# A change to a kernel

A Trainium2 kernel in raw Bass. Each change is traced through the code before it is run; then its result is given, and at the end why.

## The kernel

This version passes the check below. Parts that the changes do not touch are left out, as marked.

~~~python
import math
from contextlib import ExitStack
import concourse.bass as bass
from concourse import mybir
F32 = mybir.dt.float32
F32R = mybir.dt.float32r
ALU = mybir.AluOpType
ACT = mybir.ActivationFunctionType
AX = mybir.AxisListType.X
P = 128
D = 128
BATCH = 4
SEQ = 1024
TPB = SEQ // P
TILES = BATCH * TPB
HALF = 512
# ... lines 17 to 45 left out
class Norm:
    def __init__(self, sb, shared, rows, calls, ways=1):
# ... lines 48 to 51 left out
        self.before = shared.norms
# ... lines 53 to 62 left out
    def square(self, act, dst, n, call, way=0):
        act.wait_ge(self.centred, self.before + call + 1)
# ... lines 65 to 67 left out
    def variance(self, dve, chain, n, call, way=0, gain=1.0, add=EPS):
        dve.wait_ge(self.squared, self.before + call + 1)
        chain.link(dve.tensor_reduce(self.sums[way][:, 0:n], self.sq[way][:, 0:n * D].rearrange("p (n d) -> p n d", d=D), AX, ALU.add))
        dve.tensor_scalar(self.var[way][:, 0:n], self.sums[way][:, 0:n], gain / D, add, ALU.mult, ALU.add).then_inc(self.var_ready, 1)
    def root(self, act, n, call, way=0):
        act.wait_ge(self.var_ready, self.before + call + 1)
        act.activation(self.std[way][:, 0:n], self.var[way][:, 0:n], ACT.Sqrt).then_inc(self.std_ready, 1)
    def scale(self, dve, chain, dst, n, call, way=0):
        sums, mean, var, std, rstd = (t[way][:, 0:n] for t in (self.sums, self.mean, self.var, self.std, self.rstd))
        dve.wait_ge(self.std_ready, self.before + call + 1)
# ... lines 78 to 84 left out
def sigmoid_attention(nc, X, ident, w, folded, shared):
    with ExitStack() as ctx:
        sb = lambda name, shape, dt=F32: ctx.enter_context(nc.sbuf_tensor("a_" + name, shape, dt))
        bank = lambda name: ctx.enter_context(nc.psum_tensor("a_" + name, [P, HALF], F32))
        sem = lambda name: ctx.enter_context(nc.semaphore("a_" + name))
# ... lines 90 to 101 left out
        AT = sb("AT", [P, 3, HALF])
        oT = sb("oT", [P, SEQ])
# ... lines 104 to 107 left out
        acc = [bank(f"acc{i}") for i in range(2)]
# ... lines 109 to 115 left out
        evac = sem("evac")
# ... lines 117 to 121 left out
        pv_done = sem("pv_done")
        o_ready = sem("o_ready")
        proj_done = sem("proj_done")
        proj_taken = sem("proj_taken")
        with nc.allow_non_contiguous_dma("small vectors, once"), nc.Block() as block:
# ... lines 127 to 140 left out
            def _(pe):
                def turn_tokens(b):
                    pe.wait_ge(hn_ready, b + 1)
                    for g in range(2):
                        for j in range(4):
                            last = pe.transpose(ring[g][:, j * P:(j + 1) * P], hn[:, 4 * g + j, :], ident[:])
                        last.then_inc(turned, 1)
                def project(b, j):
                    if j < 2:
                        pe.wait_ge(evac, 6 * b + 2)
# ... lines 151 to 154 left out
                def turn_qk(b, g):
                    if g == 0:
                        pe.wait_ge(qk_ready, b + 1)
                    if g >= 2:
                        pe.wait_ge(evac, 6 * b + g + 1)
                    for j in range(4):
                        last = pe.transpose(ring[g % 2][:, j * P:(j + 1) * P], qkv[b % 2][:, 4 * (g % 2) + j, g // 2, :], ident[:])
                    last.then_inc(turned, 1)
                def scores(b, u):
# ... lines 164 to 166 left out
                    pe.matmul(score[u % 2][:], qkT[b % 2][:, 1, t * P:(t + 1) * P], qkT[b % 2][:, 0, h * HALF:(h + 1) * HALF],
# ... lines 168 to 178 left out
                for i in range(4):
                    last = pe.transpose(ring[0][:, i * P:(i + 1) * P], wnat[:, i, :], ident[:])
                last.then_inc(w_turned, 1)
# ... lines 182 to 184 left out
                for b in range(BATCH):
                    pe.wait_ge(evac, 6 * b + 6)
                    scores(b, 0)
                    for u in range(2 * TPB):
# ... lines 189 to 199 left out
                        pe.matmul(acc[h][:], qkv[b % 2][:, t, 2, :], AT[:, u % 3, :], start=t == 0, stop=t == TPB - 1).then_inc(pv_done, 1)
                    pe.wait_ge(fold.bias_ready, 2 * b + 2)
                    for h in range(2):
                        pe.wait_ge(o_ready, 2 * b + h + 1)
                        for j in range(4):
                            last = pe.matmul(proj[h][:, j * D:(j + 1) * D], oT[:, (4 * h + j) * P:(4 * h + j + 1) * P],
                                             wT[:, 3, :], start=True, stop=True)
                        last.then_inc(proj_done, 1)
            @block.scalar
            def _(act):
                def copy_tokens(b):
                    for g in range(2):
                        act.wait_ge(turned, 6 * b + g + 1)
                        act.activation(hT[:, g * HALF:(g + 1) * HALF], ring[g][:], ACT.Copy).then_inc(evac, 1)
                def copy_qk(b, g):
                    act.wait_ge(turned, 6 * b + 3 + g)
                    act.activation(qkT[b % 2][:, g // 2, (g % 2) * HALF:(g % 2 + 1) * HALF], ring[g % 2][:], ACT.Copy).then_inc(evac, 1)
# ... lines 217 to 235 left out
                for b in range(BATCH):
                    clear.act(act, b)
                    for u in range(2 * TPB):
                        act.wait_ge(scored, 16 * b + u + 1)
                        if u >= 3:
                            act.wait_ge(pv_done, 16 * b + u - 2)
# ... lines 242 to 245 left out
                    for h in range(2):
                        act.wait_ge(pv_done, 16 * b + 15 + h)
                        act.activation(oT[:, h * HALF:(h + 1) * HALF], acc[h][:], ACT.Copy).then_inc(o_ready, 1)
# ... lines 249 to 298 left out
EXPERTS = 8
HIDDEN = 512
HC = HIDDEN // P
# ... lines 302 to 326 left out
class Fold:
# ... lines 328 to 366 left out
    def tensor(self, pe, e, bank):
# ... lines 368 to 370 left out
        for a in range(2):
            for c in range(HC):
                last = pe.matmul(bank[:, a * HC + c:a * HC + c + 1], self.wbuf[e % 2][:, a, c * P:(c + 1) * P],
                                 self.eb[:, e:e + 1], start=True, stop=True)
        last.then_inc(self.made, 1)
# ... lines 376 to 391 left out
        sb = lambda name, shape, dt=F32: ctx.enter_context(nc.sbuf_tensor(tag + name, shape, dt))
# ... lines 393 to 395 left out
def sort_tokens(nc, X, ident, w, slots, gates, blocks, sorted_rows, shared, tag):
    E8 = EXPERTS
    HT = 2 * TPB
    with ExitStack() as ctx:
        sb = lambda name, shape, dt=F32: ctx.enter_context(nc.sbuf_tensor(tag + name, shape, dt))
        bank = lambda name: ctx.enter_context(nc.psum_tensor(tag + name, [P, HALF], F32))
        sem = lambda name: ctx.enter_context(nc.semaphore(tag + name))
# ... lines 403 to 410 left out
        before = sb("before", [P, P])
# ... lines 412 to 436 left out
        turn = [bank(f"turn{i}") for i in range(4)]
        lg = [bank(f"lg{i}") for i in range(2)]
        within, totals = bank("within"), bank("totals")
        (loaded, normed, gained, xf_ready, turned, evac, routed, consts, picked_ready, counted, gap_ready, exp_ready,
         slots_ready, moved) = (sem(n) for n in ("loaded", "normed", "gained", "xf_ready", "turned", "evac", "routed", "consts",
# ... lines 442 to 444 left out
        with nc.Block() as block:
# ... lines 446 to 451 left out
            def _(pool):
                pool.memset(tri[:], 1.0).then_inc(consts, 1)
                pool.memset(before[:], 1.0).then_inc(consts, 1)
# ... lines 455 to 458 left out
                pool.affine_select(out=before[:], in_=before[:], compare_op=ALU.is_gt, fill=0.0, base=0,
# ... lines 460 to 489 left out
            def _(pe):
                pe.wait_ge(loaded, 48)
                for b in range(BATCH):
                    way = b % 2
                    pe.wait_ge(xf_ready, b + 1)
                    for g in range(2):
                        for t in range(4):
                            last = pe.transpose(turn[2 * way + g][:, t * P:(t + 1) * P], xn[way][:, 4 * g + t, :], ident[:])
                        last.then_inc(turned, 1)
                    pe.wait_ge(evac, 2 * b + 2)
                    for t in range(TPB):
                        last = pe.matmul(lg[way][:, t * EXPERTS:(t + 1) * EXPERTS], xfT[way][:, t * P:(t + 1) * P], rw[:], start=True, stop=True)
                    last.then_inc(routed, 1)
                    if way:
# ... lines 504 to 508 left out
                        pe.matmul(within[:, 0:HT * E8], before[:], flat, start=True, stop=True)
                        pe.matmul(totals[:, 0:HT * E8], ones[:], flat, start=True, stop=True).then_inc(counted, 1)
            @block.scalar
            def _(act):
                for j in range(BATCH // 2):
# ... lines 514 to 517 left out
                    for way in range(2):
                        b = 2 * j + way
                        for g in range(2):
                            act.wait_ge(turned, 2 * b + g + 1)
                            act.activation(xfT[way][:, g * HALF:(g + 1) * HALF], turn[2 * way + g][:], ACT.Copy).then_inc(evac, 1)
# ... lines 523 to 607 left out
def run_experts(nc, ident, w, folded, blocks, shared, tag):
    QB = ROWS // P
    TURN_AT = 0
    with ExitStack() as ctx:
        sb = lambda name, shape, dt=F32: ctx.enter_context(nc.sbuf_tensor(tag + name, shape, dt))
        bank = lambda name: ctx.enter_context(nc.psum_tensor(tag + name, [P, HALF], F32))
        sem = lambda name: ctx.enter_context(nc.semaphore(tag + name))
        both = lambda name, shape: [sb(f"{name}{i}", shape) for i in range(2)]
# ... lines 616 to 626 left out
        turn = bank("turn")
        p1 = [bank(f"p1{i}") for i in range(2)]
        p2 = [bank(f"p2{i}") for i in range(2)]
        py = [bank(f"py{i}") for i in range(2)]
# ... lines 631 to 643 left out
        with nc.Block() as block:
            @block.sync
            def _(sp):
# ... lines 647 to 657 left out
                def step(j, t, par):
                    known = isinstance(t, int)
# ... lines 660 to 687 left out
            def _(pe):
                def up(t, par, c):
                    n = HC * t + c
                    if not (isinstance(n, int) and n < 2):
# ... lines 692 to 694 left out
                def down(j, t, par, q):
                    if q == 0:
                        pe.wait_ge(down_loaded[par], 32 * (j + 1))
                        pe.wait_ge(hT_ready, HC * (t + 1))
                        if not (isinstance(t, int) and t < 2):
                            pe.wait_ge(y_ready, t - 1)
                    for c in range(HC):
                        last = pe.matmul(py[par][:, q * D:(q + 1) * D], hT[par][:, c, q * P:(q + 1) * P], wo[par][:, c, :],
                                         start=c == 0, stop=c == HC - 1)
                    if q == QB - 1:
                        last.then_inc(down_done, 1)
                def turn_rows(j, t, par):
                    pe.wait_ge(z_loaded[par], 16 * (j + 1))
                    for q in range(QB):
                        last = pe.transpose(turn[:, q * P:(q + 1) * P], z[par][:, q, :], ident[:])
                    last.then_inc(turned, 1)
                def step(j, t, par):
                    pe.wait_ge(up_loaded[par], 32 * (j + 1))
                    pe.wait_ge(zT_ready, t + 1)
                    for c in range(HC):
                        up(t, par, c)
                        if c == 0 and not (isinstance(t, int) and t < 2):
                            down(j - 1, t - 2, par, QB - 1)
                        if c > 0 and not (isinstance(t, int) and t == 0):
# ... lines 719 to 727 left out
            def _(act):
                def tokens(t, par):
                    act.wait_ge(turned, t + 1)
                    act.activation(zT[par][:], turn[:], ACT.Copy).then_inc(zT_ready, 1)
# ... lines 732 to 740 left out
            def _(dve):
                chain = Chain(dve, shared)
                def finish(j, t, par):
                    dve.wait_ge(down_done, t + 1)
                    if not isinstance(t, int) or t >= 2:
# ... lines 746 to 755 left out
                def step(j, t, par):
                    for c in range(HC):
                        if c < HC - 1:
                            clip_x2(j, t, par, c + 1)
                        elif not (isinstance(t, int) and t == BLOCKS - 1):
                            clip_x2(j + par, t + 1, 1 - par, 0)
                        product(t, par, c)
                        if c == 1 and not (isinstance(t, int) and t < 2):
                            finish(j - 1, t - 2, par)
                def product(t, par, c):
# ... lines 766 to 770 left out
                    if not (isinstance(t, int) and t < 2) and c == 0:
# ... lines 772 to 784 left out
                for t in (BLOCKS - 2, BLOCKS - 1):
                    finish(t // 2, t, t % 2)
# ... lines 787 to 813 left out
def combine_and_store(nc, X, choices, folded, out):
    with ExitStack() as ctx:
        sb = lambda name, shape, dt=F32: ctx.enter_context(nc.sbuf_tensor("c_" + name, shape, dt))
        sem = lambda name: ctx.enter_context(nc.semaphore("c_" + name))
# ... lines 818 to 835 left out
HD = 64
# ... lines 837 to 839 left out
QT = 2
GT = 2 * QT
GPP = TPB // QT
LAG = 3
BIG = 3.0e38
def head_inputs(nc, X, ident, hT_dram, choices, folded, shared, tag):
    with ExitStack() as ctx:
        sb = lambda name, shape, dt=F32: ctx.enter_context(nc.sbuf_tensor(tag + name, shape, dt))
        sem = lambda name: ctx.enter_context(nc.semaphore(tag + name))
        combine = Combine(sb, sem, choices, folded)
        norm = Norm(sb, shared, TPB, BATCH, ways=2)
        hn = [sb(f"hn{i}", [P, TPB, D]) for i in range(2)]
        hT = [sb(f"hT{i}", [P, SEQ]) for i in range(2)]
        ring = [ctx.enter_context(nc.psum_tensor(f"{tag}ring{i}", [P, HALF], F32)) for i in range(4)]
        hn_ready, turned, evac, stored0, stored1 = (sem(n) for n in ("hn_ready", "turned", "evac", "stored0", "stored1"))
        stored = (stored0, stored1)
        with nc.Block() as block:
            @block.gpsimd
            def _(pool):
                combine.pool(pool)
            @block.vector
            def _(dve):
                chain = Chain(dve, shared)
                turns = TPB // combine.PER
                for b in range(BATCH + 1):
                    for turn in range(turns):
                        if b < BATCH:
                            combine.vector(dve, X, b * turns + turn)
                        n, way = b - 1, (b - 1) % 2
                        if n >= 0 and turn == 0:
                            dve.wait_ge(combine.added, 2 * TPB * (n + 1))
                            if n >= 2:
                                dve.wait_ge(evac, 2 * (n - 1))
                                dve.wait_ge(stored[way], 16 * (n // 2))
                            norm.centre(dve, chain, X[:, n * TPB:(n + 1) * TPB, :], hn[way][:], TPB, n, way)
                        if n >= 0 and turn == 1:
                            norm.variance(dve, chain, TPB, n, way)
                        if n >= 0 and turn == 2:
                            norm.scale(dve, chain, hn[way][:], TPB, n, way).then_inc(hn_ready, 1)
                chain.close()
            @block.scalar
            def _(act):
                for n in range(BATCH):
                    way = n % 2
                    norm.square(act, hn[way][:], TPB, n, way)
                    norm.root(act, TPB, n, way)
                    for g in range(2):
                        act.wait_ge(turned, 2 * n + g + 1)
                        act.activation(hT[way][:, g * HALF:(g + 1) * HALF], ring[2 * way + g][:], ACT.Copy).then_inc(evac, 1)
            @block.tensor
            def _(pe):
                for n in range(BATCH):
                    way = n % 2
                    pe.wait_ge(hn_ready, n + 1)
                    for g in range(2):
                        for t in range(4):
                            last = pe.transpose(ring[2 * way + g][:, t * P:(t + 1) * P], hn[way][:, 4 * g + t, :], ident[:])
                        last.then_inc(turned, 1)
            @block.sync
            def _(sp):
                for n in range(BATCH):
                    sp.wait_ge(evac, 2 * (n + 1))
                    sp.dma_start(hT_dram[:, n * SEQ:(n + 1) * SEQ], hT[n % 2][:]).then_inc(stored[n % 2], 16)
                for way in range(2):
                    sp.wait_ge(stored[way], 16 * (BATCH // 2))
def block_softmax_attention(nc, X, ident, w, choices, folded, shared):
    hT_dram = nc.dram_tensor("b_hT", [D, BATCH * SEQ], F32, kind="Internal").ap()
    head_inputs(nc, X, ident, hT_dram, choices, folded, shared, "bh_")
    with ExitStack() as ctx:
        sb = lambda name, shape, dt=F32: ctx.enter_context(nc.sbuf_tensor("b_" + name, shape, dt))
        psum = lambda name, cols: ctx.enter_context(nc.psum_tensor("b_" + name, [P, cols], F32))
        sem = lambda name: ctx.enter_context(nc.semaphore("b_" + name))
        hb = [sb(f"hb{i}", [P, SEQ]) for i in range(2)]
        wqkv = [sb(f"wqkv{i}", [P, 3, P]) for i in range(2)]
        QS = [[sb(f"QS{i}{h}", [P, SEQ], F32R) for h in range(2)] for i in range(2)]
        KH = [[sb(f"KH{i}{h}", [P, SEQ], F32R) for h in range(2)] for i in range(2)]
        KL = [[sb(f"KL{i}{h}", [P, SEQ], F32R) for h in range(2)] for i in range(2)]
        V = [sb(f"V{i}", [P, TPB, P]) for i in range(2)]
        parts = {"q": (sb("q_high", [P, SEQ], F32R), sb("q_low", [P, SEQ], F32R)),
                 "k": (sb("k_high", [P, SEQ], F32R), sb("k_low", [P, SEQ], F32R))}
        wo = sb("wo", [P, HEADS // 2, D])
        prob = [[sb(f"prob{i}{t}", [P, SEQ]) for t in range(GT)] for i in range(4)]
        bmax = [sb(f"bmax{i}", [P, GT, NB]) for i in range(2)]
        bsum = [sb(f"bsum{i}", [P, GT, NB]) for i in range(2)]
        neg_m = [sb(f"neg_m{i}", [P, GT]) for i in range(2)]
        run_max = sb("run_max", [P, GT, NB])
        run_sum = sb("run_sum", [P, GT, NB])
        drop = sb("drop", [P, GT, NB])
        rise = sb("rise", [P, GT, NB])
        inv_l = sb("inv_l", [P, GT, NB])
        weight = [sb(f"weight{i}", [P, GT, NB]) for i in range(2)]
# ... lines 931 to 937 stand in the diff
        acc = psum("acc", HALF)
        misc = psum("misc", HALF)
        names = ("wo_loaded", "loaded", "scored", "max_ready", "prob_ready", "sum_ready", "drop_ready", "rise_ready",
                 "weight_ready", "scaled", "turned", "evac", "pv_done", "o_ready", "wo_done", "wo_taken",
                 "qk_made", "high_ready", "qk_taken", "q_dealt", "k_dealt", "v_made", "v_taken")
        s = {n: sem(n) for n in names}
        (wo_loaded, loaded, scored, max_ready, prob_ready, sum_ready, drop_ready, rise_ready,
         weight_ready, scaled, turned, evac, pv_done, o_ready, wo_done, wo_taken,
         qk_made, high_ready, qk_taken, q_dealt, k_dealt, v_made, v_taken) = (s[n] for n in names)
        flat = lambda t: t[:].rearrange("p t n -> p (t n)")
        Wq, Wk, Wv, Wo = (w["L0_attn_b_" + n] for n in ("Wq", "Wk", "Wv", "Wo"))
        def slots(eng, slot):
            for r in range(8):
                slot(0, r, True, r >= LAG)
            with eng.Fori(1, PAIRS // 2) as j:
                for r in range(8):
                    slot(j, r, True, True)
            for r in range(LAG + 1):
                slot(PAIRS // 2, r, False, r < LAG)
        groups = 4 * PAIRS
        def projected(j, r, k, scores):
            if k >= 2 and scores:
                rr, n = r, k - 2
            else:
                return None
            i, par = 2 * j + rr // GPP + 1, (rr // GPP + 1) % 2
            return {0: None, 1: ("qk", i, par, n), 2: ("qk", i, par, 2 + n), 3: ("v", i, par, n)}[rr % GPP]
        with nc.Block() as block:
            @block.sync
            def _(sp):
                raw = lambda ap: ap.bitcast(F32)
                sp.dma_start(wo[:], Wo.rearrange("(c p) d -> p c d", p=P)).then_inc(wo_loaded, 16)
                def places(i):
                    b, hp = (i % PAIRS) // (HEADS // 2), i % (HEADS // 2)
                    return (b * SEQ, hp * P) if isinstance(i, int) else (sp.snap(b * SEQ), sp.snap(hp * P))
                def load(par, token, column):
                    sp.dma_start(hb[par][:], hT_dram[:, bass.ds(token, SEQ)]).then_inc(loaded, 16)
                    for a, W in enumerate((Wq, Wk, Wv)):
                        sp.dma_start(wqkv[par][:, a, :], W[:, bass.ds(column, P)]).then_inc(loaded, 16)
                def deal(kind, par):
                    high, low = parts[kind]
                    for h in range(2):
                        mine = slice(h * HD, (h + 1) * HD)
                        if kind == "q":
                            sp.dma_start(raw(QS[par][h][0:HD, :]), raw(high[mine, :])).then_inc(q_dealt, 16)
                            sp.dma_start(raw(QS[par][h][HD:P, :]), raw(low[mine, :])).then_inc(q_dealt, 16)
                        else:
                            for part, dst in ((high, KH), (low, KL)):
                                sp.dma_start(raw(dst[par][h][0:HD, :]), raw(part[mine, :])).then_inc(k_dealt, 16)
                                sp.dma_start(raw(dst[par][h][HD:P, :]), raw(part[mine, :])).then_inc(k_dealt, 16)
                load(0, *places(0))
                sp.wait_ge(qk_taken, 2)
                deal("q", 0)
                sp.wait_ge(qk_taken, 4)
                deal("k", 0)
                def pair(i, c):
                    par, at = (c + 1) % 2, places(i + 1)
                    fixed = lambda v: v if isinstance(v, int) else sp.snap(v)
                    v_before, q_parts, k_parts = (fixed(v) for v in (2 * i, 4 * i + 6, 4 * i + 8))
                    if c == 1 or not isinstance(i, int):
                        sp.wait_ge(v_made, v_before)
                    load(par, *at)
                    sp.wait_ge(qk_taken, q_parts)
                    deal("q", par)
                    sp.wait_ge(qk_taken, k_parts)
                    deal("k", par)
                for c in range(2):
                    pair(c, c)
                with sp.Fori(1, PAIRS // 2) as j:
                    for c in range(2):
                        pair(2 * j + c, c)
                sp.wait_ge(q_dealt, 64 * (PAIRS + 1))
                sp.wait_ge(k_dealt, 128 * (PAIRS + 1))
            @block.tensor
            def _(pe):
                last_use = [None]
                def misc_free():
                    if last_use[0]:
                        pe.wait_ge(*last_use[0])
                def qk_proj(i, par, u):
                    kind, h = u // 2, u % 2
                    misc_free()
                    if u == 0:
                        pe.wait_ge(loaded, 64 * (i + 1))
                    pe.matmul(misc[:], wqkv[par][:, kind, :], hb[par][:, h * HALF:(h + 1) * HALF],
                              start=True, stop=True).then_inc(qk_made, 1)
                    last_use[0] = (qk_taken, 4 * i + u + 1)
                def v_proj(i, par, h):
                    misc_free()
                    for t in range(4):
                        last = pe.matmul(misc[:, t * P:(t + 1) * P], hb[par][:, (4 * h + t) * P:(4 * h + t + 1) * P],
                                         wqkv[par][:, 2, :], start=True, stop=True)
                    last.then_inc(v_made, 1)
                    last_use[0] = (v_taken, 2 * i + h + 1)
                def pv(g, r, kp):
                    par = (r // GPP) % 2
                    pe.wait_ge(evac, 8 * g + 2 * kp + 2)
                    if kp == 0:
                        if not (isinstance(g, int) and g == 0):
                            pe.wait_ge(o_ready, g)
                        pe.wait_ge(v_taken, 2 * (g // GPP) + 2)
                    for kk in range(2):
# ... lines 1040 to 1046 stand in the diff
                    sl, par = 8 * j + r, r // GPP
                    g, gr = sl - LAG, (r - LAG) % 8
                    before = not (isinstance(sl, int) and sl <= LAG)
                    for k in range(GT):
                        if scores:
                            h, q = k // QT, (r % GPP) * QT + k % QT
                            if k == 0:
                                i = 2 * j + par
                                pe.wait_ge(q_dealt, 64 * (i + 1))
                                pe.wait_ge(k_dealt, 128 * (i + 1))
                            if not (isinstance(sl, int) and sl == 0 and k < 2):
                                pe.wait_ge(prob_ready, 4 * sl + k - 1)
                            for c in range(2):
                                for n, Kx in enumerate((KH, KL)):
                                    last = pe.matmul(score[k % 2][:, c * HALF:(c + 1) * HALF], QS[par][h][:, q * P:(q + 1) * P],
                                                     Kx[par][h][:, c * HALF:(c + 1) * HALF], start=n == 0, stop=n == 1)
                            last.then_inc(scored, 1)
                        if finish:
                            if k == 0:
                                pe.wait_ge(scaled, 4 * g + 4)
                            for h in range(2):
                                if before or k > 0:
                                    pe.wait_ge(evac, 8 * g + 2 * k + h - 1)
                                for kk in range(2):
                                    for q in range(QT):
                                        last = pe.transpose(turn[h][:, (kk * QT + q) * P:(kk * QT + q + 1) * P],
                                                            prob[gr % 4][h * QT + q][:, (2 * k + kk) * P:(2 * k + kk + 1) * P],
# ... lines 1074 to 1082 stand in the diff
                            hp = ((g - 1) // GPP) % (HEADS // 2)
                            for q in range(QT):
                                last = pe.matmul(misc[:, q * D:(q + 1) * D], oT[(gr - 1) % 2][:, q * P:(q + 1) * P],
                                                 wo[:, bass.ds(hp, 1), :].rearrange("p a d -> p (a d)"), start=True, stop=True)
                            last.then_inc(wo_done, 1)
                            last_use[0] = (wo_taken, g)
                        if k >= 2 and scores:
                            i, nxt = 2 * j + par, (par + 1) % 2
                            if r % GPP == 1:
                                qk_proj(i + 1, nxt, k - 2)
                            if r % GPP == 2:
                                qk_proj(i + 1, nxt, k)
                            if r % GPP == 3:
                                v_proj(i + 1, nxt, k - 2)
                for u in range(4):
                    qk_proj(0, 0, u)
                for h in range(2):
                    v_proj(0, 0, h)
                pe.wait_ge(wo_loaded, 16)
                for r in range(8):
                    slot(0, r, True, r >= LAG)
                with pe.Fori(1, PAIRS // 2) as j:
                    last_use[0] = (v_taken, 4 * j + 2)
                    for r in range(8):
                        slot(j, r, True, True)
                last_use[0] = (v_taken, 2 * PAIRS + 2)
                for r in range(LAG + 1):
                    slot(PAIRS // 2, r, False, r < LAG)
            @block.scalar
            def _(act):
                def high(i, u):
                    kind, h = "qk"[u // 2], u % 2
                    act.wait_ge(qk_made, 4 * i + u + 1)
                    if not (isinstance(i, int) and i == 0):
                        act.wait_ge(q_dealt if kind == "q" else k_dealt, (64 if kind == "q" else 128) * i)
                    act.activation(parts[kind][0][:, h * HALF:(h + 1) * HALF], misc[:], ACT.Copy,
                                   scale=HD ** -0.5 if kind == "q" else 1.0).then_inc(high_ready, 1)
                def v_copy(i, par, h, clear):
                    act.wait_ge(v_made, 2 * i + h + 1)
                    if clear:
                        act.wait_ge(pv_done, 16 * (i - 1))
                    act.activation(V[par][:, 4 * h:4 * h + 4, :].rearrange("p t e -> p (t e)"), misc[:], ACT.Copy).then_inc(v_taken, 1)
                def slot(j, r, scores, finish):
                    sl = 8 * j + r
# ... lines 1127 to 1146 stand in the diff
                                act.wait_ge(turned, 8 * (sl - 3))
                            act.activation(prob[r % 4][k][:], score[k % 2][:], ACT.Exp,
                                           bias=neg_m[r % 2][:, k:k + 1]).then_inc(prob_ready, 1)
                        if k == 0 and not (isinstance(sl, int) and sl == 0) and (scores or r == 0):
                            act.wait_ge(drop_ready, sl)
                            act.activation(flat(rise), flat(drop), ACT.Exp, scale=-1.0).then_inc(rise_ready, 1)
                for u in range(4):
                    high(0, u)
                for h in range(2):
                    v_copy(0, 0, h, False)
                slots(act, slot)
            @block.vector
            def _(dve):
                chain = Chain(dve, shared)
                def low(i, u):
                    kind, h = "qk"[u // 2], u % 2
                    hi, lo = (t[:, h * HALF:(h + 1) * HALF] for t in parts[kind])
                    dve.wait_ge(high_ready, 4 * i + u + 1)
                    dve.scalar_tensor_tensor(lo, misc[:], HD ** -0.5 if kind == "q" else 1.0, hi.bitcast(F32),
                                             ALU.mult, ALU.subtract).then_inc(qk_taken, 1)
                def block_sums(n, r, k):
                    dve.wait_ge(prob_ready, 4 * n + k + 1)
                    dve.tensor_reduce(bsum[r % 2][:, k, :], prob[r % 4][k][:].rearrange("p (n c) -> p n c", c=KV_BLOCK), AX,
                                      ALU.add).then_inc(sum_ready, 1)
                def slot(j, r, scores, finish):
                    sl = 8 * j + r
                    g, gr = sl - LAG, (r - LAG) % 8
                    first = isinstance(sl, int) and sl == 0
                    before = not (isinstance(sl, int) and sl <= LAG)
                    rest = not first and (scores or r == 0)
                    n, nr = sl - 1, (r - 1) % 8
                    for k in range(GT):
                        if scores:
                            dve.wait_ge(scored, 4 * sl + k + 1)
                            maxima = chain.mark(dve.tensor_reduce(bmax[r % 2][:, k, :], score[k % 2][:].rearrange("p (n c) -> p n c", c=KV_BLOCK), AX, ALU.max))
                        if k == 0 and rest:
                            m_i = chain.mark(dve.tensor_tensor_scan(flat(run_max), flat(first_low), flat(bmax[nr % 2]), 0.0, ALU.add, ALU.max))
                        if k == 1 and rest:
                            dve.wait_ge(rise_ready, n + 1)
                            chain.wait(sums)
                            scaled_sums = chain.mark(dve.tensor_tensor(flat(inv_l), flat(rise), flat(run_sum), ALU.mult))
                        if scores:
                            chain.wait(maxima)
                            dve.tensor_reduce(neg_m[r % 2][:, k:k + 1], bmax[r % 2][:, k, :], AX, ALU.max, negate=True).then_inc(max_ready, 1)
                        if k == 0 and rest:
                            block_sums(n, nr, GT - 1)
                            chain.wait(m_i)
                            gap = chain.mark(dve.tensor_tensor(run_max[:], run_max[:], neg_m[nr % 2][:].unsqueeze(2).to_broadcast([P, GT, NB]), ALU.add))
                            dve.wait_ge(sum_ready, 4 * n + 4)
                            sums = chain.mark(dve.tensor_tensor_scan(flat(run_sum), flat(first_zero), flat(bsum[nr % 2]), 0.0, ALU.mult, ALU.add))
                            chain.wait(gap)
                            dve.tensor_scalar(flat(drop), flat(run_max), -80.0, None, ALU.max).then_inc(drop_ready, 1)
                        if k == 1 and before:
                            q = (gr - 1) % GPP
                            b = (g - 1) // (4 * HEADS // 2)
                            Xq = X[:, bass.ds(b * TPB + q * QT, QT), :]
                            dve.wait_ge(wo_done, g)
                            dve.tensor_tensor(Xq, misc[:, 0:QT * D].rearrange("p (q d) -> p q d", d=D), Xq, ALU.add).then_inc(wo_taken, 1)
                        if k == 1 and rest:
                            chain.wait(scaled_sums)
                            l_i = chain.mark(dve.tensor_scalar(flat(run_sum), flat(inv_l), 1.0, None, ALU.max))
                        if k > 0 and scores:
                            block_sums(sl, r, k - 1)
                        if k == 1 and rest:
                            chain.wait(l_i)
                            inverse = chain.mark(dve.reciprocal(flat(inv_l), flat(run_sum)))
                            if not (isinstance(sl, int) and sl < 3 and scores):
                                dve.wait_ge(scaled, 4 * n - 4)
                            chain.wait(inverse)
                            dve.tensor_tensor_scan(flat(weight[nr % 2])[:, ::-1], flat(last_one)[:, ::-1], flat(inv_l)[:, ::-1], 0.0,
                                                   ALU.max, ALU.mult).then_inc(weight_ready, 1)
                        made = projected(j, r, k, scores)
                        if made and made[0] == "qk":
                            low(made[1], made[3])
                chain.link(dve.memset(first_low[:], 0.0))
                chain.link(dve.memset(first_low[:, :, 0:1], -BIG))
                chain.link(dve.memset(first_zero[:], 1.0))
                chain.link(dve.memset(first_zero[:, :, 0:1], 0.0))
                chain.link(dve.memset(last_one[:], 0.0))
                chain.link(dve.memset(last_one[:, :, NB - 1:NB], 1.0))
                for u in range(4):
                    low(0, u)
                links = GT + 6
                for r in range(8):
                    slot(0, r, True, r >= LAG)
                with dve.Fori(1, PAIRS // 2) as j:
                    chain.enter_from(j, 1, 8 * links)
                    for r in range(8):
                        slot(j, r, True, True)
                chain.leave(PAIRS // 2 - 1)
                for r in range(LAG + 1):
                    slot(PAIRS // 2, r, False, r < LAG)
                chain.close()
            @block.gpsimd
            def _(pool):
                def weigh(n, r, k):
                    pool.wait_ge(weight_ready, n + 1)
                    tile = prob[r % 4][k][:].rearrange("p (n c) -> p n c", c=KV_BLOCK)
                    pool.tensor_tensor(tile, tile, weight[r % 2][:, k, :].unsqueeze(2).to_broadcast([P, NB, KV_BLOCK]),
                                       ALU.mult).then_inc(scaled, 1)
                def slot(j, r, scores, finish):
                    sl = 8 * j + r
                    for k in range(GT):
                        if (scores or r == 0) and not (isinstance(sl, int) and sl == 0):
                            weigh(sl - 1, (r - 1) % 8, k)
                slots(pool, slot)
def program(nc, w, out):
    with ExitStack() as ctx:
        X = ctx.enter_context(nc.sbuf_tensor("X", [P, TILES, D], F32))
        ident = ctx.enter_context(nc.sbuf_tensor("ident", [P, P], F32))
        shared = Shared(lambda name: ctx.enter_context(nc.semaphore(name)))
        x_loaded = ctx.enter_context(nc.semaphore("x_loaded"))
        ident_made = ctx.enter_context(nc.semaphore("ident_made"))
        tiles = lambda t: t.rearrange("b (n p) d -> p (b n) d", p=P)
        with nc.Block() as block:
            @block.sync
            def _(sp):
                sp.dma_start(X[:], tiles(w["L0_attn_a_x"])).then_inc(x_loaded, 16)
                sp.wait_ge(x_loaded, 16)
            @block.gpsimd
            def _(pool):
                pool.memset(ident[:], 0.0).then_inc(ident_made, 1)
                pool.wait_ge(ident_made, 1)
                pool.affine_select(out=ident[:], in_=ident[:], compare_op=ALU.not_equal, fill=1.0, base=0,
                                   pattern=[[-1, P]], channel_multiplier=1).then_inc(ident_made, 1)
                pool.wait_ge(ident_made, 2)
        choices = Choices(lambda name, shape, dt=F32: ctx.enter_context(nc.sbuf_tensor(name, shape, dt)))
        folded = ExpertWeights(nc)
        sigmoid_attention(nc, X, ident, w, folded, shared)
        gated_experts(nc, X, ident, w, folded, choices, shared, "f1_")
        block_softmax_attention(nc, X, ident, w, choices, folded, shared)
        gated_experts(nc, X, ident, w, folded, choices, shared, "f2_")
        combine_and_store(nc, X, choices, folded, out)
INPUTS = ["L0_attn_a_x", "L0_attn_a_Wq", "L0_attn_a_bq", "L0_attn_a_Wk", "L0_attn_a_bk", "L0_attn_a_Wv", "L0_attn_a_bv",
          "L0_attn_a_Wo", "L0_attn_a_bo", "L0_attn_a_layerscale", "L0_attn_b_Wq", "L0_attn_b_Wk", "L0_attn_b_Wv",
          "L0_attn_b_Wo", "L0_ffn_ln_g", "L0_ffn_ln_b", "L0_ffn_router_w", "L0_ffn_eg", "L0_ffn_eb", "L0_ffn_W1",
# ... lines 1283 to 1296 left out
~~~

## The check

Each version is built for the chip and then run in the instruction-level simulator with its race detector on. The run must end, and the outputs must be finite and agree with the reference within bounds. A version can fail by a data race, a semaphore race, a deadlock, NaN or inf, wrong values, a read of memory that it has not written, or a refusal by the build. The simulator fills memory that was never written with NaN and refuses most reads of bytes that still belong to an earlier tile.

## Change 1, to the kernel above

~~~diff
--- before.py
+++ after.py
@@ -931,7 +931,7 @@
         first_low = sb("first_low", [P, GT, NB])
         first_zero = sb("first_zero", [P, GT, NB])
         last_one = sb("last_one", [P, GT, NB])
-        pT = [sb(f"pT{i}", [P, HALF]) for i in range(4)]
+        pT = [[sb(f"pT{k}{h}", [P, HALF]) for h in range(2)] for k in range(GT)]
         oT = [sb(f"oT{i}", [P, QT * P]) for i in range(2)]
         score = [psum(f"score{i}", SEQ) for i in range(2)]
         turn = [psum(f"turn{i}", HALF) for i in range(2)]
@@ -1040,7 +1040,7 @@
                         for h in range(2):
                             kt = 2 * kp + kk
                             last = pe.matmul(acc[h * HD:(h + 1) * HD, 0:QT * P], V[par][:, kt, h * HD:(h + 1) * HD],
-                                             pT[(2 * kp + h) % 4][:, kk * QT * P:(kk + 1) * QT * P],
+                                             pT[kp][h][:, kk * QT * P:(kk + 1) * QT * P],
                                              start=kt == 0, stop=kt == TPB - 1)
                     last.then_inc(pv_done, 1)
                 def slot(j, r, scores, finish):
@@ -1074,9 +1074,11 @@
                                                             ident[:])
                                 last.then_inc(turned, 1)
                         if k == 0 and before:
+                            pv(g - 1, (gr - 1) % 8, 2)
                             pv(g - 1, (gr - 1) % 8, 3)
-                        if k > 0 and finish:
-                            pv(g, gr, k - 1)
+                        if k == 2 and finish:
+                            pv(g, gr, 0)
+                            pv(g, gr, 1)
                         if k == 1 and before:
                             misc_free()
                             pe.wait_ge(o_ready, g)
@@ -1127,20 +1129,20 @@
                     g, gr = sl - LAG, (r - LAG) % 8
                     before = not (isinstance(sl, int) and sl <= LAG)
                     for k in range(GT):
+                        if k == 1 and before:
+                            act.wait_ge(pv_done, 4 * g)
+                            act.activation(oT[(gr - 1) % 2][:], acc[:, 0:QT * P], ACT.Copy).then_inc(o_ready, 1)
                         if finish:
                             for h in range(2):
                                 act.wait_ge(turned, 8 * g + 2 * k + h + 1)
-                                if before or k >= 2:
-                                    act.wait_ge(pv_done, 4 * g + k - 1)
-                                act.activation(pT[(2 * k + h) % 4][:], turn[h][:], ACT.Copy).then_inc(evac, 1)
+                                if before:
+                                    act.wait_ge(pv_done, 4 * g + k - 3)
+                                act.activation(pT[k][h][:], turn[h][:], ACT.Copy).then_inc(evac, 1)
                         made = projected(j, r, k, scores)
                         if made and made[0] == "qk":
                             high(made[1], made[3])
                         if made and made[0] == "v":
                             v_copy(*made[1:], clear=not (isinstance(made[1], int) and made[1] < 2))
-                        if k == 0 and before:
-                            act.wait_ge(pv_done, 4 * g)
-                            act.activation(oT[(gr - 1) % 2][:], acc[:, 0:QT * P], ACT.Copy).then_inc(o_ready, 1)
                         if scores:
                             act.wait_ge(max_ready, 4 * sl + k + 1)
                             if k == 0 and not (isinstance(sl, int) and sl < 4):
~~~

### Trace

1. The hunks in order.
- Hunk 1: `pT` grows from 4 tiles of [P, 512] to `pT[k][h]`, 8 tiles (GT = 4).
- Hunk 2: `pv` reads `pT[kp][h]`.
- Hunk 3: PE runs `pv(g-1, ., 2)` and `pv(g-1, ., 3)` at k = 0, and `pv(g, ., 0)` and `pv(g, ., 1)` at k = 2. No pv remains at k = 1 or k = 3.
- Hunk 4: ACT copies `acc` to `oT` at the top of k = 1 instead of late in k = 0. The `pT` wait becomes `4 * g + k - 3` under `before`, and the tile becomes `pT[k][h]`.

2. Space. The growth is 4 × 2048 = 8192 B per partition.
- Large tiles: hb 8192, wqkv 3072, QS+KH+KL 49152, V 8192, parts 16384, prob 65536, pT 16384, oT 2048. These give 168960.
- X and ident add 16896, giving 185856.
- `wo` is 512 B per head pair, and the fourteen [P, GT, NB] tiles are 16·NB bytes each.
- The Trainium skill's SBUF page gives about 208 KiB usable, 212992 B, leaving about 27000 B for these and `Choices`, whose shapes are left out. No overflow is shown.
- Names `pT00` to `pT31` are distinct. Shapes and dtypes are unchanged, so each operand stays legal. PSUM does not grow: score takes 4 banks, turn 2, acc 1, misc 1, which is 8.

3. Who writes `pT[kp][h]` before pv reads it? ACT writes `pT[k][h]` with evac reaching 8g+2k+h+1. `pv` waits `evac, 8 * g + 2 * kp + 2`. For g=0: kp=0 waits 2, kp=1 waits 4, kp=2 waits 6, kp=3 waits 8. Both h copies of that k are then complete. Index and count agree.

4. Can ACT overwrite a `pT` tile still being read? The last reader of `pT[k]` before group g is pv(g-1,k), whose increment brings pv_done to 4(g-1)+k+1 = 4g+k-3. The new wait is that number. For g=1 it is 1, 2, 3, 4 for k=0..3. For g=0 there is no wait, and all eight tiles are unused before. This needs pv_done to count in order 0,1,2,3 per group: PE issues 0,1 at k=2 of slot g+3, then 2,3 at k=0 of the next slot. The TensorE page states that MATMULs complete in program order. The reuse is closed.

5. First trips. sl=3: g=0, `before` false, finish true. PE k=0: transposes 1,2. k=1: waits evac 1 and 2 for turn[0], turn[1]. k=2: waits evac 3,4 and transposes, then pv(0,0) needs evac 2 and pv(0,1) needs 4; pv_done=2. k=3: transposes after evac 5,6. ACT meets only turned waits in this group. At sl=4, g=1: transposes wait evac 7,8, then pv(0,2) and pv(0,3) need evac 6 and 8; pv_done=4.

6. Is there a cycle at sl=4? ACT k=0 waits turned 9,10 and pv_done 1, already met. Its exp needs max_ready 17, from DVE after scored 17, which PE issued first. `rise` needs drop_ready 4, which DVE makes at its k=0 from the prior slot's maxima, after its wait for the prior probabilities. ACT k=1 then waits pv_done 4, issued by PE in k=0, and copies oT; o_ready=1. PE k=1 scores wait prob_ready 16, done in the prior slot, then the transposes wait evac 9,10, and wo waits `o_ready, g` = 1. ACT reaches that copy without needing anything PE issues after wo. No cycle there.

7. Does the DVE close one? DVE k=1 waits wo_done 1. Before this it waits scored 18, which PE issues before wo, and rise_ready 4, which ACT gives at the end of k=0. ACT's k=1 exp needs max_ready 18, which DVE issues before the wo_done wait. PE k=2 then needs prob_ready 17, evac 11,12, o_ready 1 for pv(1,0), and evac 12 for pv(1,1). ACT's k=0 exp supplies prob_ready 17 and its k=1 copies supply the rest, with pv_done wait 2 already met. At projection slots, PE's qk_proj follows pv(g,1) and needs wo_taken g, produced by DVE in k=1; ACT's `high` comes after its k=2 copies. The order is consistent on all three engines.

8. Accumulation in `acc`. pv(g,0) carries start at kt=0 and waits o_ready g; the ACT read of acc waits pv_done 4g. So the same-bank PE write and ACT read never overlap. The groups for h=0 and h=1 write partitions 0-63 and 64-127, disjoint quadrants, so one start does not clear the other's bits (PSUM page). Scores and transposes between pv(g,1) and pv(g,2) use other banks, so the open group is undisturbed, and wo and projections write `misc`.

9. `oT` reuse. ACT writes group G = g-1 after pv_done 4g. The previous reader of that tile is wo of G-2, issued at k=1 of the prior slot, ahead of pv(G,3) on PE. In-order completion closes it.

10. V reuse with pv(.,2) and pv(.,3) delayed by a slot edge. For pair i the copy occurs at sl = 4(i-1)+3, g = 4(i-1), k=2,3, waiting `pv_done, 16*(i-1)`. For i=2: g=4, wait 16; PE's k=0 of that slot finishes pv(3,3), giving 16, before v_proj at k=2. No hang and no early overwrite. `v_taken` is still waited at kp=0, ahead of the other kp of that group. Parity at g-1 with gr=0 is (−1)%8=7, giving par 1, correct for the preceding pair.

11. Middle trip j=1, r=0: g=5, gr=5. ACT waits 17,18,19,20 and pv(4,.) runs from 17 to 20. k=1 copies into oT[0], and PE wo reads `oT[(gr-1)%2]`= oT[0]. Agreement holds.

12. Last trip, j=PAIRS/2, r=3: finish false, g=4·PAIRS. PE k=0 runs pv(g-1,2) and pv(g-1,3) with evac 8g from the prior slot. ACT k=1 passes pv_done 4g and copies oT; PE wo and DVE's add follow. Every group gets exactly four pv calls: 0 and 1 at k=2 under finish, 2 and 3 one slot later under before.

13. Weighing. The riskiest new access is the ACT write to `pT[k][h]` against pv(g-1,k), closed by `act.wait_ge(pv_done, 4 * g + k - 3)`. The moved oT copy was the main deadlock candidate, and its wait is fed by PE work issued in k=0. The unprinted sizes leave only a small doubt about space. The forecast is a pass.

Verdict before the run: it passes the check (chance of passing: 92 in 100).

### Result

The version passed the check. It also gave the right result on a Trainium2 chip.

## Why change 1 passed

A near version failed with a data race:

~~~text
PsumBankConflict: PSUM bank conflict (core 0): Activation READ(b_acc) and the earlier PE WRITE(b_acc) both use PSUM bank 6, partitions 0-31, and nothing orders them: the earlier instruction is PE instruction #1267 and engine Activation is only synchronized with PE instructions through #1264.
Prior Instruction I-4479 :  PE Matmult out=[dt.float32@b_acc_set+256:[[512, 64], [1, 256]]] in=[dt.float32@b_pT00_set+256:[[512, 128], [1, 256]], dt.float32@b_V0_set+128:[[1024, 128], [1, 64]]] start_tensor_calc=False stop_tensor_calc=False tile_size=(128, 64) tile_position=(0, 0) 
[cut]
~~~

From that version to this one (the hunks that bear on the fault; one other is left out):

~~~diff
--- before.py
+++ after.py
@@ -1034,12 +1034,12 @@
                     pe.wait_ge(evac, 8 * g + 2 * kp + 2)
                     if kp == 0:
-                        if not (isinstance(g, int) and g < 2):
-                            pe.wait_ge(o_ready, g - 1)
+                        if not (isinstance(g, int) and g == 0):
+                            pe.wait_ge(o_ready, g)
                         pe.wait_ge(v_taken, 2 * (g // GPP) + 2)
                     for kk in range(2):
                         for h in range(2):
                             kt = 2 * kp + kk
-                            last = pe.matmul(acc[h * HD:(h + 1) * HD, (r % 2) * QT * P:(r % 2 + 1) * QT * P],
-                                             V[par][:, kt, h * HD:(h + 1) * HD], pT[kp][h][:, kk * QT * P:(kk + 1) * QT * P],
+                            last = pe.matmul(acc[h * HD:(h + 1) * HD, 0:QT * P], V[par][:, kt, h * HD:(h + 1) * HD],
+                                             pT[kp][h][:, kk * QT * P:(kk + 1) * QT * P],
                                              start=kt == 0, stop=kt == TPB - 1)
                     last.then_inc(pv_done, 1)
@@ -1074,12 +1074,11 @@
                                                             ident[:])
                                 last.then_inc(turned, 1)
+                        if k == 0 and before:
+                            pv(g - 1, (gr - 1) % 8, 2)
+                            pv(g - 1, (gr - 1) % 8, 3)
+                        if k == 2 and finish:
+                            pv(g, gr, 0)
+                            pv(g, gr, 1)
                         if k == 1 and before:
-                            pv(g - 1, (gr - 1) % 8, 3)
-                        if k == 1 and finish:
-                            pv(g, gr, 0)
-                        if k == 3 and finish:
-                            pv(g, gr, 1)
-                            pv(g, gr, 2)
-                        if k == 2 and before:
                             misc_free()
                             pe.wait_ge(o_ready, g)
@@ -1131,4 +1130,7 @@
                     before = not (isinstance(sl, int) and sl <= LAG)
                     for k in range(GT):
+                        if k == 1 and before:
+                            act.wait_ge(pv_done, 4 * g)
+                            act.activation(oT[(gr - 1) % 2][:], acc[:, 0:QT * P], ACT.Copy).then_inc(o_ready, 1)
                         if finish:
                             for h in range(2):
@@ -1142,8 +1144,4 @@
                         if made and made[0] == "v":
                             v_copy(*made[1:], clear=not (isinstance(made[1], int) and made[1] < 2))
-                        if k == 1 and before:
-                            act.wait_ge(pv_done, 4 * g)
-                            act.activation(oT[(gr - 1) % 2][:], acc[:, ((gr - 1) % 2) * QT * P:((gr - 1) % 2 + 1) * QT * P],
-                                           ACT.Copy).then_inc(o_ready, 1)
                         if scores:
                             act.wait_ge(max_ready, 4 * sl + k + 1)
~~~

The easiest place to break was bank-level ordering on `acc`. ACT reads it into `oT` while PE soon starts the next group there. Two lines order the pair: `act.wait_ge(pv_done, 4 * g)` holds the copy until pv(g-1,3) is complete, and `pe.wait_ge(o_ready, g)` in `pv` at `kp == 0` holds group g's first write until that copy is done.

The near version alternated column halves of `acc` and waited only for `o_ready, g - 1`, so pv(g,0) could write one half while ACT read the other. Its message shows this: the PE write is at `b_acc_set+256`, the second half, with `b_pT00_set+256` and `b_V0_set+128`. These are kp 0, kk 1, h 0, the third matmul of a pv(g,0). ACT was synchronized only through #1264, likely the last matmul of pv(g-1,3), three before #1267.

Separate columns do not help. The Trainium skill's PSUM page states that two engines on one bank and quadrant must be ordered by bank, not address, and the message names bank 6, partitions 0-31.

The `pT` reuse holds because `4 * g + k - 3` is exactly the count after pv(g-1,k), and each `pT[k][h]` now has its own tile.

The trace in hindsight. The forecast was right. Step 8 decided it for the bank: it pairs `o_ready g` with `pv_done 4g`, the ordering that the near version lost. Step 4 closes `pT`, and steps 6 and 7 the deadlock risk.

Step 9 is false in "issued at k=1 of the prior slot". The copy of group G runs in the slot with g = G+1, while wo of G-2 runs in the slot with g = G-1, two slots earlier. The order on `oT` still holds, since that wo precedes pv(G,3) on PE.

Step 2 rested on left-out sizes (`Choices`, NB, HEADS). The accepted build settles that space doubt.

To carry over. When matmul groups are moved against the copy that empties their PSUM tile, check both directions by bank and quadrant: the copy waits for the last matmul, and the next group's first write waits for the copy, even when the columns differ.
